# A change to a kernel

A Trainium2 kernel in raw Bass. Each change is traced through the code before it is run; then its result is given, and at the end why.

## The inputs

From the reference program:

~~~python
kernel_name = 'mk_seq_preln_d1_jaxref_r4_9e9750'
~~~

The reference program's inputs, by name, type and shape:

~~~text
L0_attn_X: float32 [2, 2048, 256]
L0_attn_Wq: float32 [256, 256]
L0_attn_Wv: float32 [256, 256]
L0_attn_q_norm_w: float32 [16, 16]
L0_attn_v_norm_w: float32 [16, 16]
L0_ffn_Wg: float32 [256, 32]
L0_ffn_W1: float32 [32, 256, 128]
L0_ffn_W2: float32 [32, 128, 256]
L0_ffn_W3: float32 [32, 256, 128]
L0_ffn_Ws1: float32 [256, 256]
L0_ffn_Ws2: float32 [256, 256]
L0_ffn_Ws3: float32 [256, 256]
~~~

## The kernel

This version passes the check below. Parts that the changes do not touch are left out, as marked.

~~~python
from contextlib import ExitStack
import concourse.bass as bass
from concourse import mybir
F32 = mybir.dt.float32
F16 = mybir.dt.float16
I32 = mybir.dt.int32
U32 = mybir.dt.uint32
ALU = mybir.AluOpType
ACT = mybir.ActivationFunctionType
AX_X = mybir.AxisListType.X
P = 128
LN_EPS = 1e-5
# ... lines 13 to 19 left out
        self.r3 = t % 3
        self.r4 = t % 4
        self.r8 = t % 8
        self.p = t // 2
        self.pb = self.p % 2
def pipelined(n, depth, step):
    for i in range(n + depth):
        def tile_of(skew, more=0):
            return Tile(i - skew) if 0 <= i - skew < n + more else None
# ... lines 29 to 31 left out
def wait(eng, sem, count, most=None):
    if count > 0:
        eng.wait_ge(sem, count if most is None else min(count, most))
def build(nc, X, Wq, Wv, q_norm_w, v_norm_w, Wg, W1, W2, W3, Ws1, Ws2, Ws3, out):
    B, L, D = X.shape
    H, d = q_norm_w.shape
# ... lines 38 to 41 left out
    NT = T // P
    NTB = L // P
    KC = D // P
    FC = FS // P
# ... lines 46 to 51 stand in the diff
    PADS_FROM = 8
    PADS_BY = PADS_FROM + 48
    NE = 3 * (E + 1)
    STR = T + P
    RW = D + E + E
    DST = D + E
    ROWS = T * TOP_K
    NR = 2 * H + 2
    EARLY = 5
    AHEAD1 = 5
    LAG = 3
    HG = P // d
    NP_ = H // 2
    PB = 24
    ZC = 32
# ... lines 67 to 76 stand in the diff
        return P + 2 * (j - NU) + h if mixed(j) else j
    def mixed_among(n):
# ... lines 79 to 89 left out
    ctx = ExitStack()
    with ctx:
        def sb(name, shape, dt=F32):
            return ctx.enter_context(nc.sbuf_tensor(name, shape, dt))
        def pb(name):
            return ctx.enter_context(nc.psum_tensor(name, [P, 512], F32))
        def sem(name):
            return ctx.enter_context(nc.semaphore(name))
# ... lines 98 to 102 left out
        xall = sb("xall", [P, NT, D])
# ... lines 104 to 108 left out
        ident = sb("ident", [P, P])
        tri = sb("tri", [P, P])
        wqc = sb("wqc", [P, KC])
        wvc = sb("wvc", [P, KC])
# ... lines 113 to 116 left out
        head_mask = sb("head_mask", [P, KC, P])
# ... lines 118 to 132 left out
        mv2, mv1 = mv[:, 0:8], mv[:, 8:8 + NT]
# ... lines 134 to 141 left out
        st2 = sb("st2", [P, 6])
        nb = sb("nb", [P, 2, 2])
        ss = sb("ss", [P, 4, NR])
        rr = sb("rr", [P, 2, NR])
# ... lines 146 to 149 left out
        w_bd = sb("w_bd", [P, 2, KC * P])
# ... lines 151 to 165 left out
        cut = [0]
        def part(width):
# ... lines 168 to 180 stand in the diff
        wq_in = s_sb.rearrange("p j g r l -> p (j g r l)")[:, 0:512].rearrange("p (k c) -> p k c", k=2)
        wv_in = s_sb.rearrange("p j g r l -> p (j g r l)")[:, 512:1024].rearrange("p (k c) -> p k c", k=2)
# ... lines 183 to 186 left out
        xr = xg
# ... lines 188 to 195 left out
        def w13_staged(j):
# ... lines 197 to 233 left out
        blk = sb("blk", [P, 2])
        ejc = sb("ejc", [P, 2])
# ... lines 236 to 256 stand in the diff
        y_out = [sem(f"y_out{b}") for b in range(8)]
        parts_in = [sem(f"parts_in{b}") for b in range(PB)]
# ... lines 259 to 261 left out
        QT = TG // P
        HEAD_CONSTS = 13
# ... lines 264 to 270 stand in the diff
        def _(sp):
            sp.dma_start(xall[:, 0:4, :], x_tiles[:, 0:4, :]).then_inc(S["x_first"], 16)
            sp.dma_start(wq_in, Wq.rearrange("(k p) c -> p k c", p=P)).then_inc(S["w_in"], 16)
            sp.dma_start(wv_in, Wv.rearrange("(k p) c -> p k c", p=P)).then_inc(S["w_in"], 16)
            sp.dma_start(xall[:, 4:8, :], x_tiles[:, 4:8, :]).then_inc(S["x_second"], 16)
            for wc, w in ((wqc, q_norm_w), (wvc, v_norm_w)):
# ... lines 277 to 300 left out
            def store_pad(e):
                sp.reg_load(pad_at[e % 4], pad_i[0:1, e:e + 1])
                at = nc.s_assert_within(sp.snap(pad_at[e % 4]), 0, E * STR, skip_runtime_bounds_check_because="a place of the table")
# ... lines 304 to 307 left out
            for j in range(NJ):
# ... lines 309 to 312 left out
                if mixed(j):
                    for h in range(2):
                        r = block_at[(2 * j + h) % 4]
                        sp.reg_load(r, brow[0:1, column(j, h):column(j, h) + 1])
                        at = nc.s_assert_within(sp.snap(r), 0, E * STR, skip_runtime_bounds_check_because="a half block of the table")
                        sp.dma_start(xg[h * HB:(h + 1) * HB, j % 8, :], xs[bass.ds(at, HB)]).then_inc(loaded[j % 8], 16)
                else:
                    r = block_at[j % 4]
                    sp.reg_load(r, brow[0:1, column(j):column(j) + 1])
                    at = nc.s_assert_within(sp.snap(r), 0, E * STR, skip_runtime_bounds_check_because="a block of the table")
# ... lines 323 to 343 left out
        def _(pool):
            def pool_wait(sem, count):
                wait(pool, sem, count)
            pool.memset(ident[:], 0.0).then_inc(S["ident_done"], 1)
            pool.wait_ge(S["ident_done"], 1)
            pool.affine_select(out=ident[:], in_=ident[:], compare_op=ALU.not_equal, fill=1.0, base=0,
                               pattern=[[-1, P]], channel_multiplier=1).then_inc(S["ident_done"], 1)
            c = [0]
            def chain(ins):
                c[0] += 1
                ins.then_inc(S["consts_pool"], 1)
                pool.wait_ge(S["consts_pool"], c[0])
# ... lines 356 to 368 left out
            chain(pool.affine_select(out=tri[:], in_=tri[:], compare_op=ALU.is_ge, fill=0.0, base=0,
                                     pattern=[[1, P]], channel_multiplier=-1))
            chain(pool.memset(head_mask[:], 1.0))
            for base, mult in ((0, 1), (d - 1, -1)):
                for g in range(KC):
                    v = head_mask[:, g, :].rearrange("p (h e) -> p h e", e=d)
                    chain(pool.affine_select(out=v, in_=v, compare_op=ALU.is_ge, fill=0.0, base=base,
                                             pattern=[[-d * mult, HG], [0, d]], channel_multiplier=mult))
# ... lines 377 to 382 left out
            chain(pool.affine_select(out=tri16[:], in_=tri16[:], compare_op=ALU.is_ge, fill=0.0, base=-1,
                                     pattern=[[1, P]], channel_multiplier=-1))
# ... lines 385 to 388 left out
            def scatter(a, k):
                pool.indirect_dma_start(out=xs, out_offset=bass.IndirectOffsetOnAxis(ap=posi[:, a.r8, k:k + 1], axis=0),
                                        in_=xr[:, a.r8, :], in_offset=None).then_inc(scattered[a.r8], 16)
            def step(tile_of):
                if (a := tile_of(9)) is not None:
                    pool_wait(S["xr_done"], a.t + 1)
                    pool_wait(S["prob_done"], a.p + 1)
                    pool_wait(S["dest_done"], a.t + 1)
                    pool_wait(S["pos_done"], a.p + 1)
# ... lines 398 to 408 stand in the diff
                    scatter(a, 3)
            pipelined(NT, 9, step)
            pool.wait_ge(S["ys_zeroed"], 16 * ZC)
            for j in range(NJ):
                pool.wait_ge(S["y_done"], j + 1)
                wait(pool, S["y2_done"], mixed_among(j + 1))
# ... lines 415 to 421 left out
        def _(act):
            act.preload_act_table_set("natural_log_exp_and_others")
            def normalise(t):
                if t < EARLY:
                    wait(act, S["nb1_done"], (t + 2) // 3 + 1)
                    bias, scale = nb1[:, t:t + 1], rs1[:, t:t + 1]
# ... lines 428 to 447 stand in the diff
                if (a := tile_of(6)) is not None:
                    wait(act, S["x2T_ps"], a.t + 1)
                    wait(act, S["xnT_ps"], a.t + 6, NT)
                    act.copy(x2T_all[:, :, a.t * P:(a.t + 1) * P], pT0[:, 0:D].rearrange("p (g m) -> p g m", g=KC)
                             ).then_inc(S["x2T_done"], 1)
                    if a.t == NT - 2:
                        act.wait_ge(S["ot_ps"], NT)
                        act.dma_start(w2[:], W2.rearrange("e p c -> p e c")).then_inc(S["w2_in"], 16)
                if (a := closing(tile_of(8))) is not None:
                    wait(act, S["nmx_done"], a.p + 1)
# ... lines 458 to 486 stand in the diff
                    wait(act, S["vm_done"], a.p)
                    act.copy(rk[:].rearrange("p h e -> p (h e)"), pT0[:, D:D + 2 * E]).then_inc(S["rk_done"], 1)
                if (a := closing(tile_of(7))) is not None:
# ... lines 490 to 492 left out
                    act.copy(lg[:, a.pb].rearrange("p h e -> p (h e)"), pT0[:, P:P + 2 * E]).then_inc(S["lg_done"], 1)
                if (a := closing(tile_of(6))) is not None:
# ... lines 495 to 502 stand in the diff
                    first = 0 if a.t < NT else 2 * H
                    wait(act, S["ss_done"], a.t + 1, NT)
                    wait(act, S["var2_done"], a.t + 1 - LAG)
                    act.activation(lnm[:, first:NR], ss[:, a.r4, first:NR], ACT.Ln, bias=eps_col[:]).then_inc(S["ln_done"], 1)
                if (a := closing(tile_of(7))) is not None:
                    wait(act, S["max_done"], 2 * a.p + 2)
                    act.activation(nmx[:, a.pb, :], m8[:, :, 0], ACT.Copy, scale=-1.0).then_inc(S["nmx_done"], 1)
                if (a := tile_of(1, LAG)) is not None:
                    first = 0 if a.t < NT else 2 * H
                    wait(act, S["ln_done"], a.t + 1)
                    wait(act, S["rms_done"], a.t)
                    act.activation(guess[:, first:NR], lnm[:, first:NR], ACT.Exp, scale=-0.5).then_inc(S["guess_done"], 1)
                if (a := closing(tile_of(7))) is not None:
                    wait(act, S["nmx_done"], a.p + 1)
# ... lines 517 to 530 stand in the diff
                wait(act, S["h_ps"], FC * g + m + 1)
# ... lines 532 to 621 left out
        def _(pe):
# ... lines 623 to 630 left out
            for k in range(KC):
                for n, w in enumerate((wq_in, wv_in)):
                    for o in range(KC):
                        at = n * D + o * P
# ... lines 635 to 637 left out
            def shared_half(g, m, n):
                for k in range(KC):
                    last = pe.matmul(h_bank(g, m, n)[:], ws13[:, k, n, m * P:(m + 1) * P],
                                     x2T_all[:, k, g * TG:(g + 1) * TG], start=(k == 0), stop=(k == KC - 1))
                if n == 1:
                    last.then_inc(S["h_ps"], 1)
            def shared_h(g, m):
                pe.wait_ge(S["gsh_done"], FC * (g - 1) + m + 1)
                shared_half(g, m, 0)
                shared_half(g, m, 1)
            def shared_z(g):
                pe.wait_ge(S["gsh_done"], FC * (g + 1))
                for q in range(QT):
                    wait(pe, S["z_done"], min(QT * g + q - 1, QT * LATE))
                    wait(pe, S["summed"], QT * (g - LATE) + q - 1)
                    for m in range(FC):
# ... lines 654 to 744 stand in the diff
                if (a := closing(tile_of(5))) is not None:
# ... lines 746 to 753 stand in the diff
                            last = pe.matmul(pT0[32 * j:32 * j + 32, 0:P], wg[:, k, :],
# ... lines 755 to 790 stand in the diff
            pe.matmul(pT0[:, 0:E], ones16[:], mcum[:, 0, 0, :], start=True, stop=True).then_inc(S["cnt_ps"], 1)
            pe.wait_ge(S["x2T_done"], NT)
            pe.wait_ge(S["silu_done"], 1)
            shared_half(1, 1, 1)
            pe.wait_ge(S["silu_done"], 2)
            shared_half(2, 0, 0)
# ... lines 797 to 891 left out
        def _(dve):
            c = [0]
            def chain(ins):
                c[0] += 1
                ins.then_inc(S["consts_dve"], 1)
                dve.wait_ge(S["consts_dve"], c[0])
# ... lines 898 to 948 left out
            dve.wait_ge(S["consts_pool"], HEAD_CONSTS + 1)
            dve.wait_ge(S["wc_in"], 64)
            dve.wait_ge(S["ident_done"], 2)
            halves = ident[:].rearrange("p (h k e) -> p h k e", h=2, k=KC)
            chain(dve.tensor_tensor(pick.rearrange("p (h e) -> p h e", h=2), halves[:, :, 0, :], halves[:, :, 1, :], ALU.add))
            for r in range(2):
# ... lines 955 to 968 stand in the diff
                    wait(dve, S["rank_ps"], a.p)
                    dve.tensor_tensor(mcum[:, 1 - a.pb, 0, :], mcum[:, a.pb, 1, :], mask[:, a.pb, 1, :], ALU.add
                                      ).then_inc(S["mcum_done"], 1)
                if (a := tile_of(5)) is not None:
                    wait(dve, S["rms_done"], a.t + 1 + LAG)
                    wait(dve, S["xr_done"], a.t - 1)
                    wait(dve, S["xn_done"], a.t - 2 + AHEAD1 + 1, NT)
                    if a.t + AHEAD1 < NT:
                        dve.scalar_tensor_tensor(out=nb[:, a.b, :], in0=pair(a.t, 0), scalar=-1.0, in1=rr[:, (a.t + LAG) % 2, 2 * H:NR],
                                                 op0=ALU.mult, op1=ALU.mult).then_inc(S["nb2_done"], 1)
                    else:
                        dve.scalar_tensor_tensor(out=nb[:, a.b, 0:1], in0=mv2[:, a.t % 8, 0:1], scalar=-1.0,
                                                 in1=rr[:, (a.t + LAG) % 2, 2 * H:2 * H + 1], op0=ALU.mult, op1=ALU.mult
# ... lines 982 to 1012 stand in the diff
                if (a := tile_of(4)) is not None:
                    wait(dve, S["mean2"], a.t + 1)
                    wait(dve, S["ln_done"], a.t)
                    if a.t + AHEAD1 < NT:
                        wait(dve, S["mean1"], a.t + AHEAD1 + 1)
                        dve.tensor_scalar(ss[:, (a.t + LAG) % 4, 2 * H:NR], pair(a.t, 1), LN_EPS - RMS_EPS, None, ALU.add
                                          ).then_inc(S["var2_done"], 1)
# ... lines 1020 to 1025 stand in the diff
                    dve.tensor_reduce(ss[:, a.r4, 0:2 * H], sq.rearrange("p (h e) -> p h e", e=d), AX_X, ALU.add
                                      ).then_inc(S["ss_done"], 1)
                if (a := closing(tile_of(7))) is not None:
                    wait(dve, S["lg_done"], a.p + 1)
                    wait(dve, S["nmx_done"], a.p)
                    dve.max(m8[:, 0, :], lg[:, a.pb, 0, :]).then_inc(S["max_done"], 1)
# ... lines 1032 to 1035 left out
                if (a := closing(tile_of(8))) is not None:
                    wait(dve, S["rin_done"], a.p + 1)
                    wait(dve, S["xr_done"], a.t + 1)
                    dve.tensor_tensor(xr[:, a.r8 - 1:a.r8 + 1, D:D + E], ex[:, a.pb], rin[:].unsqueeze(2).to_broadcast([P, 2, E]),
                                      ALU.mult).then_inc(S["prob_done"], 1)
                if (a := closing(tile_of(7))) is not None:
                    wait(dve, S["lg_done"], a.p + 1)
                    wait(dve, S["nmx_done"], a.p)
                    dve.max(m8[:, 1, :], lg[:, a.pb, 1, :]).then_inc(S["max_done"], 1)
# ... lines 1045 to 1059 stand in the diff
                    wait(dve, S["max_done"], 2 * a.p + 2)
                    dve.tensor_copy(v8[:, :, 0:TOP_K], m8[:, :, 0:TOP_K]).then_inc(S["v8_done"], 1)
                if (a := tile_of(1, LAG)) is not None:
                    cols = slice(0 if a.t < NT else 2 * H, NR)
                    wait(dve, S["guess_done"], a.t + 1)
                    dve.scalar_tensor_tensor(out=newt[:, 0, cols], in0=ss[:, a.r4, cols], scalar=RMS_EPS, in1=guess[:, cols],
# ... lines 1066 to 1096 left out
                if (a := closing(tile_of(8))) is not None:
                    wait(dve, S["mask_done"], a.p + 1)
                    dve.tensor_tensor_scan(xr[:, a.r8, DST:DST + E], ones_f[:, 0:E], mask[:, a.pb, 1, :],
                                           dst_f[:, a.t:a.t + 1], ALU.mult, ALU.add).then_inc(S["dest_done"], 1)
                if (a := closing(tile_of(7))) is not None:
                    wait(dve, S["repl_done"], 2 * a.p + 2)
                    wait(dve, S["rank_ps"], a.p - 1)
                    dve.tensor_tensor(mask[:, a.pb], lgr[:], lg[:, a.pb], ALU.not_equal).then_inc(S["mask_done"], 1)
# ... lines 1105 to 1119 stand in the diff
                wait(dve, S["z_ps"], QT * (g - 1))
                dve.tensor_tensor(gsh[:, g % 2, m, :], sg[:, m, :], h_bank(g, m, 1)[:], ALU.mult).then_inc(S["gsh_done"], 1)
# ... lines 1122 to 1137 left out
                dve.tensor_tensor(xall[:, t, :], xall[:, t, :], parts_bank(t)[:, 0:D], ALU.add).then_inc(S["half_sum"], 1)
                wait(dve, S["half_sum"], t + 1)
                dve.tensor_tensor(xall[:, t, :], xall[:, t, :], parts_bank(t)[:, D:2 * D], ALU.add).then_inc(S["added"], 1)
# ... lines 1141 to 1217 left out
                    dve.tensor_copy(geT[:, a.b, :], (pT1, pO)[a.b][:, 0:P]).then_inc(S["gT_done"], 1)
# ... lines 1219 to 1221 left out
                        dve.tensor_tensor(sg[:, 0, :], sg[:, 0, :], h_bank(NPRE, 0, 1)[:], ALU.mult).then_inc(S["kept"], 1)
# ... lines 1223 to 1327 left out
~~~

## The check

Each version is built for the chip and then run in the instruction-level simulator with its race detector on. The run must end, and the outputs must be finite and agree with the reference within bounds. A version can fail by a data race, a semaphore race, a deadlock, NaN or inf, wrong values, a read of memory that it has not written, or a refusal by the build. The simulator fills memory that was never written with NaN and refuses most reads of bytes that still belong to an earlier tile.

## Change 1, to the kernel above

~~~diff
--- before.py
+++ after.py
@@ -46,6 +46,7 @@
     PAIRS = T * TOP_K
     CAP = CAP_FACTOR * PAIRS // E
     HB = P // 2
+    CH = P // 2
     NM = E // 2
     NU = PAIRS // P
     NJ = NU + NM
@@ -67,10 +68,10 @@
     TG = 512
     NG = T // TG
     assert D == 256 and d == 16 and F == 128 and FS == 256 and E == 32
-    def banks_copied(t):
-        return t
-    def banks_masked(t):
-        return 3 * t
+    def scores_masked(t):
+        return 2 * t
+    def states_summed(t, c=0):
+        return 2 * t + c
     def mixed(j):
         return j >= NU
     def column(j, h=0):
@@ -168,13 +169,13 @@
             cut[0] += width
             assert cut[0] <= E * D
             return arena[:, cut[0] - width:cut[0]]
-        s_sb = part(2048).rearrange("p (j g r l) -> p j g r l", j=4, g=2, r=2)
+        s_sb = part(1024).rearrange("p (j g r l) -> p j g r l", j=4, g=2, r=2)
         sq = part(512)
         qm = part(512).rearrange("p (r g l) -> p r g l", r=2, g=2)
         qn = part(512).rearrange("p (b c) -> p b c", b=2)
         qT = part(512).rearrange("p (b g l) -> p b g l", b=2, g=2)
         vp = part(2 * NP_ * 3 * d).rearrange("p (b n k e) -> p b n k e", b=2, n=NP_, k=3)
-        xn = part(3 * 256).rearrange("p (b c) -> p b c", b=3)
+        xn = part(4 * 256).rearrange("p (b c) -> p b c", b=4)
         xnT = part(3 * 256).rearrange("p (b g m) -> p b g m", b=3, g=2)
         oT = part(256).rearrange("p (g l) -> p g l", g=2)
         wqv = part(KC * 512).rearrange("p (k c) -> p k c", k=KC)
@@ -236,21 +237,27 @@
         erow = head_mask[0:1].rearrange("p g c -> p (g c)").bitcast(I32)
         brow = w_bd[0:1, 0, :].bitcast(I32)
         pT0, pT1, pQV, pO = pb("pT0"), pb("pT1"), pb("pQV"), pb("pO")
-        pS = [pb(f"pS{j}") for j in range(4)]
-        early = {(1, 0, 0): pQV, (1, 0, 1): pO, (1, 1, 0): pT1, (1, 1, 1): pS[0], (2, 0, 0): pS[2], (2, 0, 1): pS[1],
-                 (2, 1, 0): pS[3], (2, 1, 1): pT1, (3, 0, 0): pS[2], (3, 0, 1): pS[3],
+        pS_all = ctx.enter_context(nc.psum_tensor("pS", [P, 4, 512], F32))
+        pS = [pS_all[:, j, :] for j in range(4)]
+        pQT, pOT = pS_all[:, 1, 256:512], pS_all[:, 0, 256:512]
+        pO_chunks = pS_all[:, 2:4, 256:256 + KC * CH].rearrange("p c (g l) -> p c g l", g=KC)
+        early = {(0, 0, 0): pS[1], (0, 0, 1): pS[3], (0, 1, 0): pS[2], (0, 1, 1): pS[0],
+                 (1, 0, 0): pQV, (1, 0, 1): pO, (1, 1, 0): pT1, (1, 1, 1): pS[1], (2, 0, 0): pS[2], (2, 0, 1): pS[3],
+                 (2, 1, 0): pS[0], (2, 1, 1): pT1, (3, 0, 0): pS[2], (3, 0, 1): pS[3],
                  (3, 1, 0): pT0, (3, 1, 1): pQV}
+        def carry(b, c):
+            return w_bd[:, b, c * P:(c + 1) * P].rearrange("p (g j e) -> p g j e", g=KC, j=2)
         def h_bank(g, m, n):
             return early.get((g, m, n), pS[2 * m + n])
         names = """x_first x_second x_third x_rest w_in wc_in wg_in ident_done consts_pool consts_dve zeros_dve wt_ps wt_done
             stats1 mean1 var1_done rstd1 nb1_done xn_done xnT_ps xnT_done qv_ps sq_done ss_done ln_done guess_done newta newtb rms_done
-            qn_done v_done qT_ps qm_done qT_done state_ps state_done scores_ps masked o1_ps o_ps oT_done
+            qn_done v_done qT_ps qm_done qT_done state_ps carried scores_ps masked o1_ps o_ps oT_done
             ot_ps x2_done stats2 mean2 var2_done nb2_done xr_done x2T_ps x2T_done lgT_ps lgT_done logits_ps
             lg_done max_done nmx_done v8_done repl_done exp_done rin_done prob_done mask_done
             mcum_done rank_ps rk_done vm_done p8_done pos_done dest_done ys_zeroed
             w13_in w2_in ws_in h_ps silu_done gsh_done z_ps z_done
             cnt_ps tabs pads_known spare_stored tab_blk row_ps erow_done brow_done
-            xT_ps xT_done hb_ps sge_done ge_done gT_ps gT_done y_ps y_done parts_sum parts_copied half_sum added summed s_copied masked_pool padded w13_staged w2_staged y2_done kept""".split()
+            xT_ps xT_done hb_ps sge_done ge_done gT_ps gT_done y_ps y_done parts_sum parts_copied half_sum added summed padded w13_staged w2_staged y2_done kept""".split()
         S = {n: sem(n) for n in names}
         scattered = [sem(f"scattered{b}") for b in range(8)]
         loaded = [sem(f"loaded{b}") for b in range(8)]
@@ -264,7 +271,7 @@
         ROOTS = [(0, 1), (1, 3), (4, EARLY - 4)]
         LATE = NG - 2
         POOL_CONSTS = 19
-        DVE_CONSTS = 20
+        DVE_CONSTS = 22
         NP2 = NT // 2
         block = ctx.enter_context(nc.Block())
         @block.sync
@@ -398,11 +405,6 @@
                     scatter(a, 0)
                 if (a := tile_of(9)) is not None:
                     scatter(a, 1)
-                if (a := tile_of(2)) is not None:
-                    pool_wait(S["s_copied"], banks_copied(a.t) + 1)
-                    v = s_sb[:, 1].rearrange("p g r l -> p (g r) l")
-                    pool.affine_select(out=v, in_=v, compare_op=ALU.is_ge, fill=0.0, base=0,
-                                       pattern=[[0, 4], [1, P]], channel_multiplier=-1).then_inc(S["masked_pool"], 1)
                 if (a := tile_of(9)) is not None:
                     scatter(a, 2)
                 if (a := tile_of(9)) is not None:
@@ -428,20 +430,16 @@
                 else:
                     wait(act, S["nb2_done"], t - AHEAD1 + 1)
                     bias, scale = nb[:, (t - AHEAD1) % 2, 1:2], rr[:, (t - AHEAD1 + LAG) % 2, NR - 1:NR]
-                wait(act, S["state_ps"], t - 2)
-                act.activation(xn[:, t % 3, :], xall[:, t, :], ACT.Identity, bias=bias, scale=scale).then_inc(S["xn_done"], 1)
+                wait(act, S["state_ps"], states_summed(t - 3))
+                act.activation(xn[:, t % 4, :], xall[:, t, :], ACT.Identity, bias=bias, scale=scale).then_inc(S["xn_done"], 1)
             normalise(0)
             for k in range(KC):
                 act.wait_ge(S["wt_ps"], k + 1)
                 act.copy(wqv[:, k, :], (pT0, pT1)[k][:]).then_inc(S["wt_done"], 1)
-            def copy_scores(a, j):
-                wait(act, S["scores_ps"], 4 * a.t + j + 1)
-                wait(act, S["o_ps"], a.t)
-                act.copy(s_sb[:, j].rearrange("p g r l -> p (g r l)"), pS[j][:]).then_inc(S["s_copied"], 1)
             def step(tile_of):
                 if (a := tile_of(1)) is not None:
                     wait(act, S["xnT_ps"], a.t + 1)
-                    wait(act, S["scores_ps"], 4 * (a.t - 2))
+                    wait(act, S["scores_ps"], a.t - 2)
                     act.copy(xnT[:, a.r3], pT0[:, D:2 * D].rearrange("p (g m) -> p g m", g=KC)).then_inc(S["xnT_done"], 1)
                     if a.t == 0:
                         normalise(1)
@@ -458,29 +456,29 @@
                     wait(act, S["prob_done"], a.p - 1)
                     act.activation(ex[:, a.pb, 1, :], lg[:, a.pb, 1, :], ACT.Exp, bias=nmx[:, a.pb, 1:2], scale=1.0,
                                    accum_out=se[:, a.pb, 1:2]).then_inc(S["exp_done"], 1)
-                if (a := tile_of(3)) is not None:
-                    copy_scores(a, 1)
+                if (a := tile_of(0)) is not None and a.t > 1:
+                    normalise(a.t)
+                if (a := tile_of(5)) is not None:
+                    wait(act, S["nb2_done"], a.t + 1)
+                    wait(act, scattered[a.r8], 64 * (a.t // 8))
+                    act.activation(xr[:, a.r8, 0:D], xall[:, a.t, :], ACT.Identity, bias=nb[:, a.b, 0:1],
+                                   scale=rr[:, (a.t + LAG) % 2, 2 * H:2 * H + 1]).then_inc(S["xr_done"], 1)
                 if (a := tile_of(2)) is not None:
                     wait(act, S["qT_ps"], a.t + 1)
-                    wait(act, S["scores_ps"], 4 * a.t)
+                    wait(act, S["scores_ps"], a.t)
                     for r in range(2):
                         for g in range(KC):
-                            last = act.activation(qm[:, r, g, :], pT0[:, g * P:(g + 1) * P], ACT.Copy,
+                            last = act.activation(qm[:, r, g, :], pQT[:, g * P:(g + 1) * P], ACT.Copy,
                                                   scale=mwq[:, r, g:g + 1])
                     last.then_inc(S["qm_done"], 1)
                 if (a := tile_of(2)) is not None:
                     wait(act, S["qT_ps"], a.t + 1)
                     wait(act, S["o1_ps"], a.t - 1)
-                    act.copy(qT[:, a.b], pT0[:, 0:D].rearrange("p (g m) -> p g m", g=KC)).then_inc(S["qT_done"], 1)
-                if (a := tile_of(5)) is not None:
-                    wait(act, S["nb2_done"], a.t + 1)
-                    wait(act, scattered[a.r8], 64 * (a.t // 8))
-                    act.activation(xr[:, a.r8, 0:D], xall[:, a.t, :], ACT.Identity, bias=nb[:, a.b, 0:1],
-                                   scale=rr[:, (a.t + LAG) % 2, 2 * H:2 * H + 1]).then_inc(S["xr_done"], 1)
+                    act.copy(qT[:, a.b], pQT.rearrange("p (g m) -> p g m", g=KC)).then_inc(S["qT_done"], 1)
                 if (a := tile_of(1)) is not None:
                     wait(act, S["qv_ps"], a.t + 1)
                     wait(act, S["ss_done"], a.t)
-                    act.activation(sq, pQV[:], ACT.Square, scale=float(d) ** -0.5).then_inc(S["sq_done"], 1)
+                    act.activation(sq, (pQV, pO)[a.b][:], ACT.Square, scale=float(d) ** -0.5).then_inc(S["sq_done"], 1)
                 if (a := closing(tile_of(8))) is not None:
                     wait(act, S["rank_ps"], a.p + 1)
                     wait(act, S["lgT_ps"], a.p + 2, NP2)
@@ -495,8 +493,15 @@
                     wait(act, S["lgT_ps"], a.p + 1)
                     wait(act, S["logits_ps"], a.p)
                     act.copy(lgT[:], pT0[:, 0:P]).then_inc(S["lgT_done"], 1)
-                if (a := tile_of(0)) is not None and a.t > 1:
-                    normalise(a.t)
+                if (a := tile_of(3)) is not None:
+                    wait(act, S["o_ps"], a.t + 1)
+                    wait(act, S["ot_ps"], a.t)
+                    if a.t == 0:
+                        act.wait_ge(S["wc_in"], 64)
+                    for g in range(KC):
+                        last = act.activation(oT[:, g, :].rearrange("p (c l) -> p c l", c=2), pO_chunks[:, :, g, :], ACT.Copy,
+                                              scale=wvc[:, g:g + 1])
+                    last.then_inc(S["oT_done"], 1)
                 if (a := tile_of(1, LAG)) is not None:
                     if a.t == 0:
                         act.wait_ge(S["consts_dve"], DVE_CONSTS)
@@ -517,14 +522,6 @@
                     wait(act, S["prob_done"], a.p - 1)
                     act.activation(ex[:, a.pb, 0, :], lg[:, a.pb, 0, :], ACT.Exp, bias=nmx[:, a.pb, 0:1], scale=1.0,
                                    accum_out=se[:, a.pb, 0:1]).then_inc(S["exp_done"], 1)
-                if (a := tile_of(3)) is not None:
-                    wait(act, S["o_ps"], a.t + 1)
-                    wait(act, S["ot_ps"], a.t)
-                    if a.t == 0:
-                        act.wait_ge(S["wc_in"], 64)
-                    for g in range(KC):
-                        last = act.activation(oT[:, g, :], pO[:, g * P:(g + 1) * P], ACT.Copy, scale=wvc[:, g:g + 1])
-                    last.then_inc(S["oT_done"], 1)
             pipelined(NT, 8, step)
             act.preload_act_table(ACT.Silu)
             def half_silu(g, m):
@@ -654,91 +651,98 @@
                         last = pe.matmul((pQV, pO)[q % 2][:, 0:D], gsh[:, g % 2, m, q * P:(q + 1) * P], ws2[:, m, :],
                                          start=(m == 0), stop=(m == FC - 1))
                     last.then_inc(S["z_ps"], 1)
+            def add_to_state(a, c):
+                wait(pe, S["v_done"], a.t + 1)
+                wait(pe, S["carried"], states_summed(a.t, c))
+                for g in range(KC):
+                    for j in range(4):
+                        last = pe.matmul(pT1[32 * j:32 * j + 32, g * 2 * d:(g + 1) * 2 * d],
+                                         xn[c * CH:(c + 1) * CH, a.r4, g * P + 32 * j:g * P + 32 * j + 32],
+                                         vp[c * CH:(c + 1) * CH, a.b, 4 * g + j, 0:3:2, :],
+                                         start=(a.t % NTB == 0 and c == 0 and g == 0), stop=True, skip_group_check=True)
+                last.then_inc(S["state_ps"], 1)
             def step(tile_of):
                 if (a := tile_of(5)) is not None:
                     if a.t == NT - 3:
-                        pe.wait_ge(S["masked"], banks_masked(NT))
-                        pe.wait_ge(S["s_copied"], banks_copied(NT))
+                        pe.wait_ge(S["masked"], scores_masked(NT))
                         shared_half(0, 0, 0)
                     wait(pe, S["xr_done"], a.t + 1)
-                    wait(pe, S["qT_done"], a.t + 4, NT)
-                    wait(pe, S["qm_done"], a.t + 4, NT)
                     wait(pe, S["lg_done"], (a.t - 1) // 2)
                     wait(pe, S["rk_done"], (a.t - 2) // 2)
                     wait(pe, S["lgT_done"], a.t // 2)
+                    wait(pe, S["x2T_done"], a.t)
+                    wait(pe, S["xnT_done"], a.t + 5, NT)
                     for c in range(KC):
                         last = pe.transpose(pT0[:, c * P:(c + 1) * P], xr[:, a.r8, c * P:(c + 1) * P], ident[:])
                     last.then_inc(S["x2T_ps"], 1)
                     if a.t == NT - 2:
                         shared_half(0, 1, 0)
                     if a.t == NT - 1:
+                        pe.wait_ge(S["x2_done"], NT)
                         shared_half(0, 1, 1)
                 if (a := tile_of(0)) is not None:
                     wait(pe, S["xn_done"], a.t + 1)
-                    wait(pe, S["qT_done"], a.t - 1)
-                    wait(pe, S["qm_done"], a.t - 1)
+                    wait(pe, S["xnT_done"], a.t)
+                    wait(pe, S["x2T_done"], a.t - 5)
                     for g in range(KC):
-                        last = pe.transpose(pT0[:, D + g * P:D + (g + 1) * P], xn[:, a.r3, g * P:(g + 1) * P], ident[:])
+                        last = pe.transpose(pT0[:, D + g * P:D + (g + 1) * P], xn[:, a.r4, g * P:(g + 1) * P], ident[:])
                     last.then_inc(S["xnT_ps"], 1)
                 if (a := tile_of(2)) is not None:
                     if a.t == 0:
                         pe.wait_ge(S["consts_dve"], DVE_CONSTS)
                     wait(pe, S["qm_done"], a.t + 1)
-                    wait(pe, S["masked"], banks_masked(a.t))
-                    wait(pe, S["s_copied"], banks_copied(a.t))
+                    wait(pe, S["qT_done"], a.t + 1)
+                    wait(pe, S["oT_done"], a.t)
+                    wait(pe, S["x2_done"], a.t - 1)
                     for g in range(KC):
-                        for j in range(4):
-                            last = pe.matmul(pS[j][:, g * 256:(g + 1) * 256], xnT[32 * j:32 * j + 32, a.r3, g, :],
-                                             qm[32 * j:32 * j + 32, :, g, :], start=(g == 0), stop=True,
-                                             skip_group_check=True)
-                            if g == KC - 1:
-                                last.then_inc(S["scores_ps"], 1)
-                if (a := tile_of(3)) is not None:
-                    wait(pe, S["oT_done"], a.t + 1)
-                    for g in range(KC):
-                        last = pe.transpose(pO[:, D + g * P:D + (g + 1) * P], oT[:, g, :], ident[:])
-                    last.then_inc(S["ot_ps"], 1)
-                    if a.t == NT - 2:
-                        pe.wait_ge(S["state_done"], NT - 1)
-                        shared_half(1, 1, 0)
-                    if a.t == NT - 1:
-                        shared_half(0, 0, 1)
+                        for c in range(2):
+                            for j in range(4):
+                                last = pe.matmul(pS[j][c * CH:(c + 1) * CH, g * P:(g + 1) * P],
+                                                 xnT[32 * j:32 * j + 32, a.r3, g, c * CH:(c + 1) * CH],
+                                                 qm[32 * j:32 * j + 32, :, g, c * CH:(c + 1) * CH],
+                                                 start=(g == 0), stop=True, skip_group_check=True)
+                    last.then_inc(S["scores_ps"], 1)
+                if (a := tile_of(0)) is not None:
+                    wait(pe, S["xnT_done"], a.t + 1)
+                    wait(pe, S["qn_done"], a.t - 1)
+                    wait(pe, S["v_done"], a.t - 1)
+                    pe.matmul((pQV, pO)[a.b][:], xnT[:, a.r3, 0, :], wqv[:, 0, :], start=True, stop=False)
                 if (a := tile_of(1)) is not None:
                     if a.t == 0:
                         keep_busy(2, 512)
                     wait(pe, S["qn_done"], a.t + 1)
-                    wait(pe, S["x2T_done"], a.t - 3)
-                    wait(pe, S["xnT_done"], a.t + 2, NT)
+                    wait(pe, S["masked"], scores_masked(a.t - 1) + 1)
                     for g in range(KC):
-                        last = pe.transpose(pT0[:, g * P:(g + 1) * P], qn[:, a.b, g * P:(g + 1) * P], ident[:])
+                        last = pe.transpose(pQT[:, g * P:(g + 1) * P], qn[:, a.b, g * P:(g + 1) * P], ident[:])
                     last.then_inc(S["qT_ps"], 1)
                     if a.t == NT - 1:
                         pe.wait_ge(S["ws_in"], 48)
-                        pe.wait_ge(S["v_done"], NT)
+                        pe.wait_ge(S["v_done"], NT - 1)
                         shared_half(1, 0, 0)
                 if (a := tile_of(0)) is not None:
-                    wait(pe, S["xnT_done"], a.t + 1)
-                    wait(pe, S["qn_done"], a.t)
-                    wait(pe, S["v_done"], a.t)
-                    for k in range(KC):
-                        last = pe.matmul(pQV[:], xnT[:, a.r3, k, :], wqv[:, k, :], start=(k == 0), stop=(k == KC - 1))
-                    last.then_inc(S["qv_ps"], 1)
+                    pe.matmul((pQV, pO)[a.b][:], xnT[:, a.r3, 1, :], wqv[:, 1, :], start=False, stop=True).then_inc(S["qv_ps"], 1)
+                if (a := tile_of(3)) is not None:
+                    wait(pe, S["oT_done"], a.t + 1)
+                    wait(pe, S["masked"], scores_masked(a.t + 1) + 1, scores_masked(NT))
+                    for g in range(KC):
+                        last = pe.transpose(pOT[:, g * P:(g + 1) * P], oT[:, g, :], ident[:])
+                    last.then_inc(S["ot_ps"], 1)
+                    if a.t == NT - 1:
+                        shared_half(0, 0, 1)
                 if (a := closing(tile_of(6))) is not None:
                     if a.t == NT - 1:
-                        pe.wait_ge(S["x2_done"], NT)
+                        pe.wait_ge(S["v_done"], NT)
                         shared_half(1, 0, 1)
                     wait(pe, S["lgT_done"], a.p + 1)
                     wait(pe, S["x2T_done"], a.t + 2, NT)
-                    wait(pe, S["qT_done"], a.t + 6, NT)
-                    wait(pe, S["qm_done"], a.t + 6, NT)
+                    wait(pe, S["xnT_done"], a.t + 7, NT)
                     pe.matmul(pT0[:, P:P + 2 * E], lgT[:], pick, start=True, stop=True).then_inc(S["logits_ps"], 1)
                 if (a := closing(tile_of(7))) is not None:
                     wait(pe, S["mask_done"], a.p + 1)
                     wait(pe, S["mcum_done"], 2 * a.p + 1)
                     wait(pe, S["lg_done"], a.p + 1)
                     wait(pe, S["x2T_done"], a.t + 3, NT)
-                    wait(pe, S["qT_done"], a.t + 7, NT)
-                    wait(pe, S["qm_done"], a.t + 7, NT)
+                    wait(pe, S["xnT_done"], a.t + 8, NT)
                     pe.matmul(pT0[:, D:D + 2 * E], tri16[:], mask[:, a.pb].rearrange("p h e -> p (h e)"), start=True, stop=False)
                     pe.matmul(pT0[:, D:D + 2 * E], ones16[:], mcum[:, a.pb].rearrange("p h e -> p (h e)"), start=False, stop=True
                               ).then_inc(S["rank_ps"], 1)
@@ -746,8 +750,7 @@
                     if a.t == 1:
                         pe.wait_ge(S["wg_in"], 16)
                     wait(pe, S["x2T_done"], a.t + 1)
-                    wait(pe, S["qT_done"], a.t + 5, NT)
-                    wait(pe, S["qm_done"], a.t + 5, NT)
+                    wait(pe, S["xnT_done"], a.t + 6, NT)
                     for h in range(2):
                         for k in range(KC):
                             j = KC * h + k
@@ -755,36 +758,37 @@
                                              x2T_all[:, k, (a.t - 1 + h) * P:(a.t + h) * P], start=True, stop=True,
                                              skip_group_check=True)
                     last.then_inc(S["lgT_ps"], 1)
+                if (a := tile_of(2)) is not None and a.t < NT - 1:
+                    add_to_state(a, 1)
                 if (a := tile_of(2)) is not None:
                     wait(pe, S["qT_done"], a.t + 1)
-                    wait(pe, S["state_done"], a.t)
-                    wait(pe, S["x2_done"], a.t)
+                    wait(pe, S["carried"], states_summed(a.t, 1) + 1)
+                    wait(pe, S["masked"], scores_masked(a.t + 1))
                     for g in range(KC):
-                        for j in range(4):
-                            at = g * P + 32 * j
-                            last = pe.matmul(pO[32 * j:32 * j + 32, g * P:(g + 1) * P], w_bd[:, a.b, at:at + 32], qT[:, a.b, g, :],
-                                             start=(g == 0), stop=False, skip_group_check=True)
+                        for turn in range(2):
+                            for j in range(4):
+                                i = j // 2
+                                c = (i + turn) % 2
+                                last = pe.matmul(pO_chunks[32 * j:32 * j + 32, c, g, :], carry(a.b, c)[i * CH:(i + 1) * CH, g, j % 2, :],
+                                                 qT[i * CH:(i + 1) * CH, a.b, g, c * CH:(c + 1) * CH],
+                                                 start=(g == 0), stop=False, skip_group_check=True)
                     last.then_inc(S["o1_ps"], 1)
-                if (a := tile_of(2)) is not None and a.t < NT - 1:
-                    wait(pe, S["v_done"], a.t + 1)
-                    wait(pe, S["state_done"], a.t)
-                    for g in range(KC):
-                        for j in range(4):
-                            last = pe.matmul(pT1[32 * j:32 * j + 32, g * 2 * d:(g + 1) * 2 * d],
-                                             xn[:, a.r3, g * P + 32 * j:g * P + 32 * j + 32], vp[:, a.b, 4 * g + j, 0:3:2, :],
-                                             start=(a.t % NTB == 0 and g == 0), stop=True, skip_group_check=True)
-                    last.then_inc(S["state_ps"], 1)
                 if (a := tile_of(2)) is not None:
                     wait(pe, S["v_done"], a.t + 1)
-                    wait(pe, S["masked"], banks_masked(a.t + 1))
-                    wait(pe, S["masked_pool"], banks_copied(a.t + 1))
                     for g in range(KC):
                         for r in range(2):
-                            for j in range(4):
-                                last = pe.matmul(pO[32 * j:32 * j + 32, g * P:(g + 1) * P],
-                                                 vp[:, a.b, 4 * g + j, r:r + 2, :], s_sb[:, j, g, r, :],
-                                                 start=False, stop=(r == 1), skip_group_check=True)
+                            for c in range(2):
+                                for j in range(4):
+                                    last = pe.matmul(pO_chunks[32 * j:32 * j + 32, c, g, :],
+                                                     vp[c * CH:(c + 1) * CH, a.b, 4 * g + j, r:r + 2, :],
+                                                     s_sb[c * CH:(c + 1) * CH, j, g, r, :],
+                                                     start=False, stop=(r == 1), skip_group_check=True)
                     last.then_inc(S["o_ps"], 1)
+                if (a := tile_of(1)) is not None:
+                    add_to_state(a, 0)
+                if (a := tile_of(2)) is not None and a.t == NT - 1:
+                    pe.wait_ge(S["carried"], states_summed(NT - 1, 1))
+                    shared_half(1, 1, 0)
             pipelined(NT, 7, step)
             pe.wait_ge(S["mcum_done"], NT)
             pe.wait_ge(S["rk_done"], NP2)
@@ -955,14 +959,31 @@
                 chain(dve.tensor_scalar(mwq[:, r, :], wqc[:], par_f[:, r:r + 1], None, ALU.mult))
             for g in range(KC):
                 chain(dve.tensor_scalar(head_mask[:, g, :], head_mask[:, g, :], wqc[:, g:g + 1], None, ALU.mult))
+            chain(dve.tensor_copy(head_mask[CH:P, :, 0:CH], head_mask[CH:P, :, CH:P]))
+            chain(dve.tensor_copy(tri[CH:P, 0:CH], tri[CH:P, CH:P]))
             chain(dve.tensor_copy(padrow[:, DST:DST + E], pdst_i[:]))
             assert c[0] == DVE_CONSTS
             bias1(2)
-            def mask_scores(a, j):
-                wait(dve, S["scores_ps"], 4 * a.t + j + 1)
+            def mask_scores(a, half):
+                banks = slice(2 * half, 2 * half + 2)
+                wait(dve, S["scores_ps"], a.t + 1)
                 wait(dve, S["o_ps"], a.t)
-                dve.tensor_tensor(s_sb[:, j].rearrange("p g r l -> p (g r) l"), pS[j][:].rearrange("p (n l) -> p n l", l=P),
-                                  tri[:].unsqueeze(1).to_broadcast([P, 4, P]), ALU.mult).then_inc(S["masked"], 1)
+                dve.tensor_tensor(s_sb[:, banks].rearrange("p j g r l -> p j (g r) l"),
+                                  pS_all[:, banks, 0:4 * CH].rearrange("p j (n l) -> p j n l", l=CH),
+                                  tri[:, 0:CH].unsqueeze(1).unsqueeze(1).to_broadcast([P, 2, 4, CH]), ALU.mult).then_inc(S["masked"], 1)
+            def carry_state(t, c):
+                if c == 0:
+                    wait(dve, S["state_ps"], states_summed(t))
+                    wait(dve, S["o1_ps"], t - 1)
+                else:
+                    wait(dve, S["state_ps"], states_summed(t, 1))
+                    wait(dve, S["o1_ps"], t - 1)
+                if c == 0 and t % NTB == 0:
+                    dve.memset(carry(t % 2, 0), 0.0).then_inc(S["carried"], 1)
+                else:
+                    dve.tensor_tensor(carry(t % 2, c),
+                                      pT1[:, 0:KC * 2 * d].rearrange("p (g e) -> p g e", g=KC).unsqueeze(2).to_broadcast([P, KC, 2, 2 * d]),
+                                      head_mask[:, :, 0:CH].rearrange("p g (j e) -> p g j e", j=2), ALU.mult).then_inc(S["carried"], 1)
             def step(tile_of):
                 if (a := closing(tile_of(9))) is not None:
                     wait(dve, S["mcum_done"], 2 * a.p + 1)
@@ -982,31 +1003,38 @@
                                                  ).then_inc(S["nb2_done"], 1)
                 if (a := tile_of(3)) is not None:
                     mask_scores(a, 0)
-                if (a := tile_of(4)) is not None:
-                    wait(dve, S["ot_ps"], a.t + 1)
-                    dve.tensor_tensor(xall[:, a.t, :], xall[:, a.t, :], pO[:, D:2 * D], ALU.add).then_inc(S["x2_done"], 1)
+                if (a := tile_of(2)) is not None:
+                    wait(dve, S["rms_done"], a.t + 1)
+                    wait(dve, S["o_ps"], a.t - 1)
+                    wait(dve, S["state_ps"], states_summed(a.t - 1))
+                    dve.tensor_tensor(vp[:, a.b, :, 0:3:2, :], (pQV, pO)[a.b][:, D:2 * D].rearrange("p (n r e) -> p n r e", r=2, e=d),
+                                      rr[:, a.b, H:2 * H].rearrange("p (n r) -> p n r", r=2).unsqueeze(3).to_broadcast([P, NP_, 2, d]),
+                                      ALU.mult).then_inc(S["v_done"], 1)
+                if (a := tile_of(3)) is not None:
+                    carry_state(a.t, 1)
+                if (a := tile_of(3)) is not None:
+                    mask_scores(a, 1)
                 if (a := closing(tile_of(8))) is not None:
                     wait(dve, S["mask_done"], a.p + 1)
                     wait(dve, S["mcum_done"], 2 * a.p)
                     wait(dve, S["rank_ps"], a.p - 1)
                     dve.tensor_tensor(mcum[:, a.pb, 1, :], mcum[:, a.pb, 0, :], mask[:, a.pb, 0, :], ALU.add
                                       ).then_inc(S["mcum_done"], 1)
-                if (a := tile_of(3)) is not None:
-                    mask_scores(a, 3)
-                if (a := tile_of(4)) is not None:
-                    wait(dve, S["x2_done"], a.t + 1)
-                    dve.bn_stats(st2[:], xall[:, a.t, :]).then_inc(S["stats2"], 1)
-                if (a := tile_of(3)) is not None:
-                    mask_scores(a, 2)
-                if (a := tile_of(4)) is not None:
-                    wait(dve, S["stats2"], a.t + 1)
-                    dve.bn_aggr(mv2[:, a.t % 8, :], st2[:]).then_inc(S["mean2"], 1)
                 if (n := tile_of(-6)) is not None:
                     if n.t == 8:
                         dve.wait_ge(S["x_third"], 16)
                     if n.t == 16:
                         dve.wait_ge(S["x_rest"], 16)
                     stats1(n.t)
+                if (a := tile_of(4)) is not None:
+                    wait(dve, S["ot_ps"], a.t + 1)
+                    dve.tensor_tensor(xall[:, a.t, :], xall[:, a.t, :], pOT, ALU.add).then_inc(S["x2_done"], 1)
+                if (a := tile_of(4)) is not None:
+                    wait(dve, S["x2_done"], a.t + 1)
+                    dve.bn_stats(st2[:], xall[:, a.t, :]).then_inc(S["stats2"], 1)
+                if (a := tile_of(4)) is not None:
+                    wait(dve, S["stats2"], a.t + 1)
+                    dve.bn_aggr(mv2[:, a.t % 8, :], st2[:]).then_inc(S["mean2"], 1)
                 if (a := closing(tile_of(8))) is not None:
                     wait(dve, S["exp_done"], 2 * a.p + 2)
                     dve.reciprocal(rin[:], se[:, a.pb, :]).then_inc(S["rin_done"], 1)
@@ -1020,6 +1048,8 @@
                     else:
                         dve.tensor_scalar(ss[:, (a.t + LAG) % 4, 2 * H:2 * H + 1], mv2[:, a.t % 8, 1:2], LN_EPS - RMS_EPS, None, ALU.add
                                           ).then_inc(S["var2_done"], 1)
+                if (a := tile_of(3)) is not None and a.t < NT - 1:
+                    carry_state(a.t + 1, 0)
                 if (a := tile_of(1)) is not None:
                     wait(dve, S["sq_done"], a.t + 1)
                     wait(dve, S["ln_done"], a.t - 3)
@@ -1045,15 +1075,6 @@
                 if (a := closing(tile_of(8))) is not None:
                     wait(dve, S["vm_done"], a.p + 1)
                     dve.max(p8[:, 0, :], vm[:, 0, :]).then_inc(S["p8_done"], 1)
-                if (a := tile_of(3)) is not None and a.t < NT - 1:
-                    wait(dve, S["state_ps"], a.t + 1)
-                    wait(dve, S["o1_ps"], a.t)
-                    if (a.t + 1) % NTB == 0:
-                        dve.memset(w_bd[:, 1 - a.b, :], 0.0).then_inc(S["state_done"], 1)
-                    else:
-                        dve.tensor_tensor(w_bd[:, 1 - a.b, :].rearrange("p (g j c) -> p g j c", g=KC, j=4),
-                                          pT1[:, 0:KC * 2 * d].rearrange("p (g c) -> p g c", g=KC).unsqueeze(2).to_broadcast([P, KC, 4, 2 * d]),
-                                          head_mask[:].rearrange("p g (j c) -> p g j c", j=4), ALU.mult).then_inc(S["state_done"], 1)
                 if (n := tile_of(-6)) is not None:
                     mean1(n.t)
                 if (a := closing(tile_of(7))) is not None:
@@ -1105,15 +1126,8 @@
                 if (a := tile_of(1)) is not None:
                     wait(dve, S["rms_done"], a.t + 1)
                     wait(dve, S["qT_ps"], a.t - 1)
-                    dve.tensor_tensor(qn[:, a.b, :].rearrange("p (h e) -> p h e", e=d), pQV[:, 0:D].rearrange("p (h e) -> p h e", e=d),
+                    dve.tensor_tensor(qn[:, a.b, :].rearrange("p (h e) -> p h e", e=d), (pQV, pO)[a.b][:, 0:D].rearrange("p (h e) -> p h e", e=d),
                                       rr[:, a.b, 0:H].unsqueeze(2).to_broadcast([P, H, d]), ALU.mult).then_inc(S["qn_done"], 1)
-                if (a := tile_of(1)) is not None:
-                    wait(dve, S["rms_done"], a.t + 1)
-                    wait(dve, S["o_ps"], a.t - 1)
-                    wait(dve, S["state_ps"], a.t - 1)
-                    dve.tensor_tensor(vp[:, a.b, :, 0:3:2, :], pQV[:, D:2 * D].rearrange("p (n r e) -> p n r e", r=2, e=d),
-                                      rr[:, a.b, H:2 * H].rearrange("p (n r) -> p n r", r=2).unsqueeze(3).to_broadcast([P, NP_, 2, d]),
-                                      ALU.mult).then_inc(S["v_done"], 1)
             pipelined(NT, 9, step)
             def half_gate(g, m):
                 wait(dve, S["silu_done"], FC * g + m + 1)
~~~

### Trace

1. Hunks in the diff's order.
- Constants: `CH = 64`; `scores_masked(t)=2t`, `states_summed(t,c)=2t+c` replace the per-bank counts.
- Arena: `s_sb` 2048 to 1024, `xn` three to four slots, so net 768 fewer.
- PSUM: `pS_all [P,4,512]`; `pQT` = bank 1 upper half, `pOT` = bank 0 upper half, `pO_chunks` = columns 256:384 of banks 2 and 3. `early` gains group 0; `carry(b,c)` views `w_bd`.
- Semaphores: `state_done`, `s_copied`, `masked_pool` go; `carried` arrives.
- `DVE_CONSTS` 20 to 22.
- Pool: the score mask is removed.
- ACT: `normalise` uses `t % 4`; `copy_scores` goes; `qm`/`qT` read `pQT`; `sq` reads `(pQV, pO)[a.b]`; `oT` reads `pO_chunks`.
- PE: half-tile state sums, chunked scores, split qv product, moved transposes, chunked o1 and o.
- DVE: two constant copies, two-bank masks, `carry_state`, moved `v_done`, x2 from `pOT`.

2. Space and constants. Four single-bank tensors plus a four-bank one make 8 banks. The arena shrinks. `wq_in` and `wv_in` need 1024 columns of `s_sb`, and `part(1024)` gives exactly that. The two added `chain` copies make 22. They move columns 64:128 to 0:64 on partitions 64 to 127, so the folded triangle matches chunk 1. Closed.

3. Do the state counts agree? `add_to_state` runs (0,0) at step 1, then (0,1),(1,0) at step 2; (t,c) is `state_ps` number 2t+c+1. DVE runs `carry_state(0,1)` and `(1,0)` at step 3, then (1,1),(2,0); (t,c) is `carried` number 2t+c. Carry (0,0) is never issued; its zeros rest on omitted setup, as the initial `w_bd` did before. PE waits `carried >= 2t+c`, so each carry reads `pT1` before the next sum. `wait(dve, S["o1_ps"], t - 1)` frees `w_bd[t%2]`. The last sum is (NT-1,0), and `carry_state(NT-1,1)` needs 2NT-1: met. Closed.

4. Is there a cycle? The end of PE step 1 needs `v_done >= 1`, from the start of DVE step 2, which needs only `rms_done >= 1`. PE step 2, `add_to_state(0,1)`, needs `carried >= 1`, from DVE step 3. Ahead of that stand `mask_scores(0,0)` (scores issued earlier in PE step 2) and v(1) (`rms_done >= 2`). A middle trip t=10 has the same shape. No cycle shows.

5. SBUF reuse. xn(t) replaces xn(t-4), last read by sum (t-4,1), number 2(t-3); `states_summed(t - 3)` is that. v(t) waits 2(t-1) and `o_ps >= t-1`, covering v(t-2). `xnT` waits `scores_ps >= t-2`, covering slot t-3. `s_sb` waits `o_ps >= t`. Closed.

6. `pT0`. Does xnT(i) write while ACT copies x2T(i-5)? PE waits only `x2T_done >= i-5`, but the copy itself has `wait(act, S["xnT_ps"], a.t + 6, NT)`, count i+1 for that tile, so it starts after xnT(i). Closed. The changed waits on logits, ranks and lgT similarly cover the latest xnT copy.

7. `pQV`/`pO`. qv(t) waits `qn_done >= t-1` and `v_done >= t-1`, so tile t-2 has been read. The product is split around the `pQT` transposes, which are in another bank. `keep_busy(2, 512)` now falls after the k=0 matmul of tile 1 in `pO`; its destination bank is omitted, so nothing is claimed about it.

8. Accumulation bits. The Trainium skill's PSUM page says a start clears bits over the whole bank on the written quadrants. Scores use start at g=0 for each half, and g=1 finds clear bits. In o1, each quadrant j starts once in each of banks 2 and 3 at g=0; no other start enters those banks before o adds. For `pT1`, only the first half of a sequence starts. Row tiles in o1: j=0,1 use rows 0:64, j=2,3 rows 64:128; `i = j // 2` keeps a quadrant on one row tile. The later o matmuls change row tile on some bank and quadrant after o1 in PE order; the skill warns of overlapping row tiles, but how the simulator treats this is not shown.

9. Bank 1: qT(t) waits `masked >= 2(t-1)+1`, so banks 0 and 1 of scores t-1 have been read. Scores(t) waits `qm_done` and `qT_done` at t+1. Banks 2 and 3: o1(t) waits `masked >= 2(t+1)`, and scores(t) waits `oT_done >= t`. Closed.

10. Bank 0, middle trip. ot(10) is issued at PE step 13, after scores(11), whose `wait(pe, S["x2_done"], a.t - 1)` asks 10, meaning x2(9) has read `pOT`. The overwrite by ot(10) is then ordered. At t=0 nothing precedes it.

11. Bank 0, last trip. ot(NT-1) is issued at PE step NT+2, where `tile_of(2)` is None, so there is no scores(NT). The last `x2_done` wait was in scores(NT-1): count NT-2, covering x2(0) to x2(NT-3). ot(NT-2) was written at step NT+1. Does anything order x2(NT-2), the DVE read of `pOT`, before ot(NT-1)?
- `masked` is capped at 2NT, met by `mask_scores(NT-1, 1)` in DVE step NT+2. In that step x2(NT-2) comes after it.
- `oT_done >= NT`: ACT waits `o_ps >= NT` and `ot_ps >= NT-1`, both PE increments.
- Earlier in ACT step NT+2, xr(NT-3) waits `nb2_done >= NT-2`, which precedes the masks in DVE step NT+2. Its `rms_done >= NT+1` is from DVE step NT+1.
- PE's tile-5 part with a.t = NT-3 waits `xr_done >= NT-2`, `x2T_done >= NT-3` and old logits counts; all precede x2(NT-2). The end of PE step NT+1 waits `carried >= 2NT-1`, also before it.
- `pe.wait_ge(S["x2_done"], NT)` stands only at a.t == NT-1 of tile 5, step NT+4, too late.
The removed o1 wait, `wait(pe, S["x2_done"], a.t)`, gave NT-1 at t=NT-1 and used to cover this overwrite. Nothing printed replaces it. The printed waits therefore leave a write/read pair on bank 0, columns 256:512, unordered. By usual timing DVE would finish first, since o1, o and the ACT copy lie between, but that is not an order.

12. Tail banks. `shared_half(0,0,0)` takes `pS[1]` after all masks; (0,0,1) takes `pS[3]` after `oT_done` NT; (0,1,0) takes `pS[2]` later; (0,1,1) takes `pS[0]` after `x2_done` NT. (1,0,0) takes `pQV` after `v_done` NT-1, where the last even tile is NT-2. (1,0,1) takes `pO` after `v_done` NT, and (1,1,0) takes `pT1` after the final carry. All closed.

13. Weighing. Counts, layouts and buffer reuse hold. The one fault met is step 11: PE's last `pOT` transpose is unordered against DVE's read of the preceding tile. It exists on every schedule as a missing order, though values would probably stay right. With the race detector on, the forecast is a data race; the row-tile transition and the hidden `keep_busy` bank are lesser risks.

Verdict before the run: it fails with a data race (chance of passing: 23 in 100).

### Result

The version failed with a data race.

~~~text
PsumBankConflict: PSUM bank conflict (core 0): PE WRITE(pS) and the earlier PE WRITE(pS) both use PSUM bank 6, partitions 64-95, and nothing orders them: the earlier instruction is PE instruction #75 and engine PE is only synchronized with PE instructions through #60. PSUM collision: two Tensor Engine matmuls from different row tiles (stationary operands at SBUF partitions 64 and 0, tiling mode 64x32) write the same PSUM bank quadrant (partitions 64-95 and 64-95) without ordering. The PE array runs different row tiles of one tiling mode concurrently; on trn2 this is NRT error 1004 (PSUM_COLLISION) at 4 or more fp32 columns per matmul and silently wrong sums at 1-2 columns.
Prior Instruction I-8520 :  PE Matmult out=[dt.float32@pS_set+132416:[[2048, 32], [1, 64]]] in=[dt.float32@w2_set+526976:[[8192, 64], [1, 64]], dt.float32@w_bd_set+32832:[[512, 64], [1, 32]]] start_tensor_calc=False stop_tensor_calc=False tile_size=(64, 32) tile_position=(64, 64) 
Current Instruction I-8525 :  PE Matmult out=[dt.float32@pS_set+132352:[[2048, 32], [1, 64]]] in=[dt.float32@w2_set+512:[[8192, 64], [1, 64]], dt.float32@w2_set+3168:[[8192, 64], [1, 32]]] start_tensor_calc=False stop_tensor_calc=False tile_size=(64, 32) tile_position=(0, 64) 
~~~

## Trying a fix

Step 8 left this open. I-8520 is o1: `w_bd` at partition 64, j=2, c=0, g=1, turn=1. I-8525 is o's first j=2, c=0 write, with `vp` at partition 0. Both hit bank 6, partitions 64-95; only queue order stands between. The chunked o1 takes row tile `i = j // 2`, o takes c; j=0,1 with c=1 clash likewise. PE must wait for its own `o1_ps` before o, keeping the chunking.

Two other faults are mended. Step 11's missing `x2_done` wait returns before `ot`. Also, `carry_state(t, c)` is `carried` number 2t+c and the total is 2NT-1, yet o1 waits `states_summed(a.t, 1) + 1`, which is 2NT at the last tile and is never reached. Number 2t+1 is the carry it reads.

~~~diff
--- before.py
+++ after.py
@@ -725,4 +725,5 @@
                     wait(pe, S["oT_done"], a.t + 1)
                     wait(pe, S["masked"], scores_masked(a.t + 1) + 1, scores_masked(NT))
+                    wait(pe, S["x2_done"], a.t)
                     for g in range(KC):
                         last = pe.transpose(pOT[:, g * P:(g + 1) * P], oT[:, g, :], ident[:])
@@ -763,5 +764,5 @@
                 if (a := tile_of(2)) is not None:
                     wait(pe, S["qT_done"], a.t + 1)
-                    wait(pe, S["carried"], states_summed(a.t, 1) + 1)
+                    wait(pe, S["carried"], states_summed(a.t, 1))
                     wait(pe, S["masked"], scores_masked(a.t + 1))
                     for g in range(KC):
@@ -774,4 +775,5 @@
                                                  start=(g == 0), stop=False, skip_group_check=True)
                     last.then_inc(S["o1_ps"], 1)
+                    pe.wait_ge(S["o1_ps"], a.t + 1)
                 if (a := tile_of(2)) is not None:
                     wait(pe, S["v_done"], a.t + 1)
~~~

The last o1 matmul raises `o1_ps`, so the wait completes all of o1 before o changes row tile. The `x2_done` wait is new only for the last tile, and x2(NT-2) needs only the earlier `ot`, so no cycle arises. The `carried` count becomes reachable. Remaining risks are left-out lines: the bank of `keep_busy`, which now falls inside tile 1's split product in `pO`, and later uses of `tri` and the arena. Passing is more likely than not. Chance of passing: 66 in 100.

The patched version failed with a data race.

~~~text
RaceCondition: Single-core race (core 0)
READ(tri16) without proper synchronization with prior op WRITE(tri16) which is Pool instruction #29, but this READ is only synchronized with Pool instructions through #27.
Prior Instruction I-1963 :  PL TensorScalarAffineSelect wait:S[consts_pool]>=15 out=[dt.float16@tri16_set:[[128, 128], [1, 128]]] in=[R[Pool_zero], dt.float16@tri16_set:[[128, 128], [1, 128]]] base=-1 pattern=[[1, 128]] channel_multiplier=-1 compare_op=AluOpType.is_ge fill_value=nan  update:S[consts_pool]++1
Current Instruction I-9198 :  PE Matmult wait:S[xnT_done]>=9 out=[dt.float32@pT0_set+256:[[512, 128], [1, 64]]] in=[dt.float16@mask_set:[[128, 128], [1, 64]], dt.float16@tri16_set:[[128, 128], [1, 128]]] start_tensor_calc=True stop_tensor_calc=False tile_size=(128, 128) tile_position=(0, 0) 
~~~

### A second try, on top of the first

The run shows that the bank 6 conflict is gone and that it hid another fault; nothing in it contradicts the first cause. PE's first rank matmul, I-9198, reads `tri16` while Pool instruction #29, I-1963, is unordered. I-1963 waits for `consts_pool` 15, so it raises the count to 16. DVE's waits on `consts_pool` go no further than `HEAD_CONSTS + 1`, 14, two counts earlier, and PE inherits Pool only through #27.

Before the change, o waited for `masked_pool`, raised by Pool after all these constants. The change removed the Pool mask and that wait, and with it the order. PE must wait for the constants themselves. The first o is the place where the order was lost, and it also serves readers behind `o_ps`. `POOL_CONSTS` is likely the final count and likely covers `ones16` too.

~~~diff
--- before.py
+++ after.py
@@ -776,4 +776,6 @@
                     last.then_inc(S["o1_ps"], 1)
                     pe.wait_ge(S["o1_ps"], a.t + 1)
+                    if a.t == 0:
+                        pe.wait_ge(S["consts_pool"], POOL_CONSTS)
                 if (a := tile_of(2)) is not None:
                     wait(pe, S["v_done"], a.t + 1)
~~~

The wait puts every counted Pool constant before the first o matmul, so the later rank matmuls read an ordered `tri16`. The removed `masked_pool` wait already held PE until Pool had passed its constants, so no new cycle is expected, provided that 19 is reached before the pipeline. Remaining risks are that count, the destination of `keep_busy`, and faults in the tail that this run did not reach. Chance of passing: 66 in 100.

The patched version passed the check.

The run confirms that the three waits and the lowered count together remove the reported faults; it was not on a chip. No run tested the `x2_done` wait or the `carried` count alone. The patch cures: the chunking stays, and the missing orders are made. That 19 is the final Pool count was a guess at left-out lines. A wait before the first rank matmul would also protect `tri16`.

## Why change 1 failed

The deciding rule is in the Trainium skill's PSUM page: different row tiles may not write one bank and quadrant at the same time, and software must order them. At 64 columns a chip is exposed too, with error 1004. Before the change, o1 and o read all 128 rows, so no row tile changed between them.

The second rule: a removed wait also takes away every order that was only inherited through it.

The trace in hindsight. The outcome was reached by a wrong cause: step 11 blamed DVE against PE on `pOT`. Step 8 found the true place but left it open ("how the simulator treats this is not shown").

Step 3, "Closed", is false: it never counted o1's `carried` wait. Step 4, "No cycle shows", holds as far as it goes, but a wait whose count is never reached needs no cycle to hang. By the printed lines o1's `carried` wait would have hung at the last tile; that hang was not run, and the patched version lowers the count.

Step 13, "Counts, layouts and buffer reuse hold", is false: that count was a fault. It also ranked the row-tile transition among the "lesser risks", though it was the fault reported.

The trace also missed what PE lost with the `masked_pool` wait: its order after Pool's late constants.

Step 11's missing order stands by the printed waits, but no run showed it, and in the unpatched version PE would have hung at the last o1 before reaching that `ot`. Step 7 left `keep_busy` open; step 3 leaned on omitted setup.

To carry over. Where matmuls use row tiles, list row tile, bank and quadrant for each block of them. Wherever the row tile changes on one bank and quadrant within one tiling mode, check that PE has waited for the earlier writes to complete, on its own semaphore or through another engine that waited for them, or has an explicit drain between; queue order is not enough. Also recount each wait at the last tile against the total increments, and for each wait removed, list what later reads and writes inherited from it.
